# A change to a kernel

A Trainium2 kernel in raw Bass. Each change is traced through the code before it is run; then its result is given, and at the end why.

## The inputs

From the reference program:

~~~python
kernel_name = 'mk_adj_resnorm_d1_adj_r2_8797a3'
_drawn_inputs = setup_inputs
def setup_inputs(seed: int=0):
    np.random.seed(seed)
    _w = jnp.asarray
    def _rec_inputs():
        import jax
        import jax.numpy as jnp
        _gk = jax.random.key(seed)
        x = -0.0002928 + 1 * jax.random.normal(jax.random.fold_in(_gk, 1), (8, 1024, 128), jnp.float32)
        _w = (1.0 + jnp.arange(1024, dtype=jnp.float32)) ** (-0.5)
        _w = _w / _w.mean()
        _pij = jnp.clip(0.0078125 * _w[:, None] * _w[None, :], 0.0, 1.0)
        _a = jax.random.uniform(jax.random.fold_in(_gk, 2), (8, 1024, 1024)) < _pij
        _af = _a.astype(jnp.float32)
        adj = _af
        _nm = jnp.ones((8, 1024), dtype=bool)
        nodemask = jnp.where(_nm, 1.0, 0.0).astype(jnp.float32)
        return (x, adj, nodemask)
    x, adj, nodemask = _rec_inputs()
    def _L0_gnn_setup():
        import jax, jax.numpy as jnp
        import numpy as np
        B, N, C, L = (32, 512, 128, 4)
        def _gru_cell(m, h, w_ih, w_hh, b_ih, b_hh):
            gx = m @ w_ih.T + b_ih
            gh = h @ w_hh.T + b_hh
            xr, xz, xn = jnp.split(gx, 3, axis=-1)
            hr, hz, hn = jnp.split(gh, 3, axis=-1)
            r = jax.nn.sigmoid(xr + hr)
            z = jax.nn.sigmoid(xz + hz)
            n = jnp.tanh(xn + r * hn)
            return (1.0 - z) * n + z * h
        key = jax.random.key(seed)
        ks = jax.random.split(key, 8)
        x = jax.random.normal(ks[0], (B, N, C), dtype=jnp.float32)
        adj = jax.random.randint(ks[1], (B, N, N), 0, 2).astype(jnp.float32)
        mask = jnp.ones((B, N), dtype=jnp.float32)
        s = 1.0 / np.sqrt(C)
        weight = jax.random.uniform(ks[2], (L, C, C), minval=-s, maxval=s, dtype=jnp.float32)
        w_ih = jax.random.uniform(ks[3], (L, 3 * C, C), minval=-s, maxval=s, dtype=jnp.float32)
        w_hh = jax.random.uniform(ks[4], (L, 3 * C, C), minval=-s, maxval=s, dtype=jnp.float32)
        b_ih = jax.random.uniform(ks[5], (L, 3 * C), minval=-s, maxval=s, dtype=jnp.float32)
        b_hh = jax.random.uniform(ks[6], (L, 3 * C), minval=-s, maxval=s, dtype=jnp.float32)
        return {'x': x, 'adj': adj, 'mask': mask, 'weight': weight, 'w_ih': w_ih, 'w_hh': w_hh, 'b_ih': b_ih, 'b_hh': b_hh}
    _L0_gnn_all = _L0_gnn_setup()
    _L0_gnn_in = {k: v for k, v in _L0_gnn_all.items() if k in ('weight', 'w_ih', 'w_hh', 'b_ih', 'b_hh')}
    del _L0_gnn_all
    return {'x': x, 'adj': adj, 'nodemask': nodemask, 'L0_gnn_weight': _L0_gnn_in['weight'], 'L0_gnn_w_ih': _L0_gnn_in['w_ih'], 'L0_gnn_w_hh': _L0_gnn_in['w_hh'], 'L0_gnn_b_ih': _L0_gnn_in['b_ih'], 'L0_gnn_b_hh': _L0_gnn_in['b_hh']}
def setup_inputs(seed=0):
    import zlib
    import numpy as np
    out = dict(_drawn_inputs(seed))
    spreads = {}
    factors = {}
    for name, (base, spread) in spreads.items():
        noise = np.random.default_rng([zlib.crc32(name.encode()), seed]).standard_normal(out[name].shape)
        drawn = base * np.exp(spread * noise) if base else spread * noise
        out[name] = jnp.asarray(drawn.astype(out[name].dtype))
    for name, factor in factors.items():
        out[name] = (out[name] * factor).astype(out[name].dtype)
    return out
~~~

## The kernel

This version passes the check below. Parts that the changes do not touch are left out, as marked.

~~~python
from contextlib import ExitStack
import concourse.bass as bass
from concourse import mybir
F32 = mybir.dt.float32
F32R = mybir.dt.float32r
I32 = mybir.dt.int32
ALU = mybir.AluOpType
ACT = mybir.ActivationFunctionType
AX = mybir.AxisListType
P = 128
EPS = 1e-5
def gnn_kernel(nc, x, adj, nodemask, weight, w_ih, w_hh, b_ih, b_hh, out):
    B, N, C = x.shape
    L = weight.shape[0]
    NB = N // P
    H = N // 2
    HB = NB // 2
    G = 3
    PAIRS = B // 2
    STEPS = 2 * L
    HS = 2 * STEPS
    HS_IN = HS - 4
    LOWBITS = 0xFFF
    ctx = ExitStack()
    with ctx:
        def sb(name, shape, dt=F32):
            return ctx.enter_context(nc.sbuf_tensor(name, shape, dt))
        def sem(name):
            return ctx.enter_context(nc.semaphore(name))
        adj_hi = sb("adj_hi", [P, 2, NB, N], F32R)
# ... lines 31 to 33 left out
        nat_hi = sb("nat_hi", [P, 2, NB, C], F32R)
        nat_lo = sb("nat_lo", [P, 2, NB, C], F32R)
        hT = sb("hT", [P, 2, N])
# ... lines 37 to 40 left out
        work = sb("work", [P, 4, 2, H])
        r_sb, z_sb, t_sb, n_sb = (work[:, i] for i in range(4))
        wx_hi = sb("wx_hi", [P, L, G * C], F32R)
        wx_lo = sb("wx_lo", [P, L, G * C], F32R)
        wh_hi = sb("wh_hi", [P, L, G * C], F32R)
        wh_lo = sb("wh_lo", [P, L, G * C], F32R)
        ident = sb("ident", [P, P])
        ones = sb("ones", [P, P])
        rows = sb("rows", [P, 2, P])
        bias = sb("bias", [P, 2, L * G])
        bsum = sb("bsum", [P, L * G])
        mask = sb("mask", [P, B * NB])
        low = sb("low", [P, N], I32)
        lowf = sb("lowf", [P, 1])
        flag = sb("flag", [P, 1], I32)
# ... lines 56 to 60 left out
        p_S = [ctx.enter_context(nc.psum_tensor(f"p_S{h}", [P, H], F32)) for h in range(2)]
        p_r = ctx.enter_context(nc.psum_tensor("p_r", [P, H], F32))
        p_z = ctx.enter_context(nc.psum_tensor("p_z", [P, H], F32))
        p_hn = ctx.enter_context(nc.psum_tensor("p_hn", [P, H], F32))
        p_xn = ctx.enter_context(nc.psum_tensor("p_xn", [P, H], F32))
        p_tr = [ctx.enter_context(nc.psum_tensor(f"p_tr{h}", [P, HB, P], F32)) for h in range(2)]
        p_start = [[p_S[0], p_S[1], p_r, p_z], [p_hn, p_xn, p_tr[0], p_tr[1]]]
        def flat(t):
            return t[:, :] if len(t.shape) == 2 else t[:, :, :].rearrange("p a b -> p (a b)")
        w_nat = work[:, 0].rearrange("p a b -> p (a b)")[:, 0:L * C].rearrange("p (l d) -> p l d", l=L)
        wih_nat = work[:, 1:3].rearrange("p a b c -> p (a b c)")[:, 0:L * G * C].rearrange("p (q d) -> p q d", q=L * G)
        whh_nat = hT[:, :, :].rearrange("p a b -> p (a b)")[:, 0:L * G * C].rearrange("p (q d) -> p q d", q=L * G)
        wT = y[:, 0].rearrange("p a b -> p (a b)")[:, 0:L * C]
        wihT = y[:, 1].rearrange("p a b -> p (a b)")[:, 0:2 * G * C]
        ident_zero = sem("ident_zero")
        ident_made = sem("ident_made")
        rows_in = sem("rows_in")
        w_in = sem("w_in")
        start_tr = sem("start_tr")
        start_copied = sem("start_copied")
        start_joined = sem("start_joined")
        start_hi = sem("start_hi")
        start_lo = sem("start_lo")
        rows_tr = sem("rows_tr")
        rows_out = sem("rows_out")
        adj_loaded = [sem(f"adj_loaded{j}") for j in range(NB)]
        adj_ready = sem("adj_ready")
        adj_checked = sem("adj_checked")
        low_zero = sem("low_zero")
        x_loaded = [sem(f"x_loaded{s}") for s in range(2)]
        y_loaded = [sem(f"y_loaded{s}") for s in range(2)]
        out_stored = [sem(f"out_stored{s}") for s in range(2)]
        xnat_hi = sem("xnat_hi")
        xnat_lo = sem("xnat_lo")
# ... lines 95 to 97 left out
        s_done = sem("s_done")
# ... lines 99 to 104 left out
        r_act = sem("r_act")
# ... lines 106 to 122 left out
        y_normed = sem("y_normed")
        low_masked = sem("low_masked")
        low_red = sem("low_red")
        low_sum = sem("low_sum")
        flag_made = sem("flag_made")
# ... lines 128 to 144 left out
        CHAIN = 5
# ... lines 146 to 148 left out
        out_v = out.rearrange("b (j p) c -> b p j c", p=P)
        def pairs(eng, body):
            body(0, True, False)
            with eng.Fori(1, PAIRS - 1) as p:
                body(p, False, False)
            body(PAIRS - 1, False, True)
        def general(eng, body, stores=False):
            eng.wait_ge(flag_made, 1)
            with eng.If(eng.value_load(flag[0:1, 0:1], min_val=0, max_val=1) != 0):
                with eng.Fori(0, B) as b:
                    body(b)
                if stores:
                    eng.wait_ge(out_stored[1], 16 * (PAIRS + B))
        def half(h):
            return slice(h * H, (h + 1) * H)
        block = ctx.enter_context(nc.Block())
        @block.sync
        def _(sp):
            sp.dma_start(w_nat, weight.rearrange("l p d -> p l d")).then_inc(w_in, 16)
            sp.dma_start(wih_nat, w_ih.rearrange("l (q p) d -> p (l q) d", p=P)).then_inc(w_in, 16)
            sp.dma_start(whh_nat, w_hh.rearrange("l (q p) d -> p (l q) d", p=P)).then_inc(w_in, 16)
            sp.dma_start(rows[0:L * G, 0, :], b_ih.rearrange("l (q p) -> (l q) p", p=P)).then_inc(rows_in, 16)
            sp.dma_start(rows[L * G:2 * L * G, 0, :], b_hh.rearrange("l (q p) -> (l q) p", p=P)).then_inc(rows_in, 16)
            sp.dma_start(rows[0:B * NB, 1, :], nodemask.rearrange("b (j p) -> (b j) p", p=P)).then_inc(rows_in, 16)
            sp.dma_start(x_in[:, 0], x_v[0]).then_inc(x_loaded[0], 16)
            for j in range(NB):
                sp.dma_start(adj_in[:, j], adj_v[0, j]).then_inc(adj_loaded[j], 16)
            sp.dma_start(x_in[:, 1], x_v[1]).then_inc(x_loaded[1], 16)
            for j in range(NB):
                sp.wait_ge(adj_ready, j + 1)
                sp.wait_ge(adj_checked, j + 1)
                sp.dma_start(adj_in[:, j], adj_v[1, j]).then_inc(adj_loaded[j], 16)
            def next_adj(p, s):
                for j in range(NB):
                    sp.wait_ge(adj_checked, NB * (2 * p + 1 + s) + j + 1)
                    sp.wait_ge(adj_ready, NB * (2 * p + 1 + s) + j + 1)
                    sp.dma_start(adj_in[:, j], adj_v[2 * p + 2 + s, j]).then_inc(adj_loaded[j], 16)
            def store(p, s):
                sp.wait_ge(y_normed, 2 * p + s + 1)
                sp.dma_start(out_v[2 * p + s], y[:, s]).then_inc(out_stored[s], 16)
            def body(p, first, last):
                if first:
                    sp.wait_ge(start_joined, L)
                else:
                    store(p - 1, 1)
                for s in range(2):
                    if not first:
                        sp.wait_ge(out_stored[s], 16 * p)
                    sp.dma_start(y[:, s], x_v[2 * p + s]).then_inc(y_loaded[s], 16)
                if not last:
                    next_adj(p, 0)
                    for s in range(2):
                        sp.wait_ge(x_tr, 4 * p + 2 * s + 2)
                        sp.wait_ge(xnat_lo, 2 * p + s + 1)
                        sp.dma_start(x_in[:, s], x_v[2 * p + 2 + s]).then_inc(x_loaded[s], 16)
                    next_adj(p, 1)
                store(p, 0)
            pairs(sp, body)
            store(PAIRS - 1, 1)
            for s in range(2):
                sp.wait_ge(out_stored[s], 16 * PAIRS)
            def graph(b):
                sp.dma_start(adj_in[:, :, :], adj_v[b].rearrange("j p n -> p j n")).then_inc(g_loaded, 16)
                sp.dma_start(x_in[:, 0], x_v[b]).then_inc(g_loaded, 16)
                sp.wait_ge(out_stored[1], 16 * PAIRS + 16 * b)
                sp.dma_start(y[:, 0], x_v[b]).then_inc(g_loaded, 16)
                sp.wait_ge(g_normed, b + 1)
                sp.dma_start(out_v[b], y[:, 0]).then_inc(out_stored[1], 16)
            general(sp, graph, stores=True)
        @block.tensor
        def _(pe):
            pe.wait_ge(ident_made, 1)
            pe.wait_ge(w_in, 48)
            for l in range(L):
                pw, pi, ph, pj = p_start[l % 2]
                if l >= 2:
                    pe.wait_ge(start_lo, l - 1)
                nc.tensor.transpose(flat(pw)[:, 0:C], w_nat[:, l], ident[:, :])
                for q in range(G):
                    nc.tensor.transpose(flat(pi)[:, q * C:(q + 1) * C], wih_nat[:, G * l + q], ident[:, :])
                for q in range(G):
                    last = nc.tensor.transpose(flat(ph)[:, q * C:(q + 1) * C], whh_nat[:, G * l + q], ident[:, :])
                last.then_inc(start_tr, 1)
                pe.wait_ge(start_copied, l + 1)
                nc.tensor.matmul(flat(pj)[:, 0:G * C], wT[:, l * C:(l + 1) * C],
                                 wihT[:, (l % 2) * G * C:(l % 2 + 1) * G * C],
                                 start=True, stop=True).then_inc(start_joined, 1)
            pe.wait_ge(start_lo, L)
            pe.wait_ge(rows_in, 48)
            nc.tensor.transpose(p_r[:, 0:2 * L * G], rows[0:2 * L * G, 0, :], ident[0:2 * L * G, 0:2 * L * G])
            nc.tensor.transpose(p_z[:, 0:B * NB], rows[0:B * NB, 1, :], ident[0:B * NB, 0:B * NB]).then_inc(rows_tr, 1)
            pe.wait_ge(rows_out, 2)
            def transpose_x(p, s, first):
                pe.wait_ge(x_loaded[s], 16 * (p + 1))
                for h in range(2):
                    if not first:
                        pe.wait_ge(y_added, 4 * (p - 1) + 2 * s + h + 1)
                    elif s == 1:
                        pe.wait_ge(xT_done, h + 1)
                    for i in range(HB):
                        last = nc.tensor.transpose(p_tr[h][:, i, :], x_in[:, s, h * HB + i], ident[:, :])
                    last.then_inc(x_tr, 1)
            def transpose_h(p, g, h):
                pe.wait_ge(h_new, HS * p + 2 * g + h + 1)
                if g == STEPS - 1:
                    pass
                for i in range(HB):
                    n0 = h * H + i * P
                    last = nc.tensor.transpose(p_tr[h][:, i, :], hT[:, g % 2, n0:n0 + P], ident[:, :])
                last.then_inc(h_tr, 1)
            def aggregate(p, g):
                l, s = divmod(g, 2)
                if l == 0:
                    pe.wait_ge(xnat_lo, 2 * p + s + 1)
                else:
                    pe.wait_ge(nat_split, HS_IN * p + 2 * (g - 2) + 2)
                for h in range(2):
                    for j in range(NB):
                        if l == 0 and h == 0:
                            pe.wait_ge(adj_ready, NB * (2 * p + s) + j + 1)
                        for part in (nat_hi, nat_lo):
                            last = nc.tensor.matmul(p_S[h][:, :], part[:, s, j], adj_hi[:, s, j, half(h)],
                                                    start=(j == 0 and part is nat_hi),
                                                    stop=(j == NB - 1 and part is nat_lo))
                    last.then_inc(s_done, 1)
            def product(bank, w, l, q, v, start, stop):
                w_h, w_l = w
                v_h, v_l = v
                cols = slice(q * C, (q + 1) * C)
                nc.tensor.matmul(bank[:, :], w_h[:, l, cols], v_h, start=start, stop=False)
                nc.tensor.matmul(bank[:, :], w_h[:, l, cols], v_l, start=False, stop=False)
                return nc.tensor.matmul(bank[:, :], w_l[:, l, cols], v_h, start=False, stop=stop)
            def gates(p, g, h, first):
# ... lines 282 to 304 left out
                product(p_z, (wx_hi, wx_lo), l, 1, fed, False, True).then_inc(z_done, 1)
            def transpose_former(p, g, h, first):
                if g == 0:
                    if not first:
                        pe.wait_ge(xT_done, 4 * p + h + 1)
                        transpose_h(p - 1, STEPS - 1, h)
                else:
                    if g == 1:
                        pe.wait_ge(xT_done, 4 * p + 2 + h + 1)
                    else:
                        pe.wait_ge(nat_split, HS_IN * p + 2 * (g - 2) + h + 1)
                    transpose_h(p, g - 1, h)
            def body(p, first, last):
                for g in range(STEPS):
                    if g < 2:
                        transpose_x(p, g, first)
                    aggregate(p, g)
                    for h in range(2):
                        transpose_former(p, g, h, first)
                        gates(p, g, h, first)
            pairs(pe, body)
            for h in range(2):
                pe.wait_ge(y_added, 4 * (PAIRS - 1) + h + 1)
                transpose_h(PAIRS - 1, STEPS - 1, h)
            pe.wait_ge(low_red, 1)
            nc.tensor.matmul(p_r[:, 0:1], ones[:, :], lowf[:, 0:1], start=True, stop=True).then_inc(low_sum, 1)
            def graph(b):
                pe.wait_ge(g_loaded, 48 * b + 48)
                for h in range(2):
                    for i in range(HB):
                        last = nc.tensor.transpose(p_tr[h][:, i, :], x_in[:, 0, h * HB + i], ident[:, :])
                    last.then_inc(g_xtr, 1)
                for l in range(L):
                    if l:
                        pe.wait_ge(g_nat, (L - 1) * b + l)
                    for h in range(2):
                        for j in range(NB):
                            last = nc.tensor.matmul(p_S[h][:, :], x_in[:, 0, j], adj_in[:, j, half(h)],
                                                    start=(j == 0), stop=(j == NB - 1))
                        last.then_inc(g_s, 1)
                    for h in range(2):
                        m = 2 * L * b + 2 * l + h
                        if l == 0:
                            pe.wait_ge(g_xT, 2 * b + h + 1)
                        if l or h:
                            pe.wait_ge(g_dve, CHAIN * m)
                        pe.wait_ge(g_s_out, m + 1)
                        for bank, q, fed, state in ((p_r, 0, True, True), (p_z, 1, True, True),
                                                    (p_hn, 2, False, True), (p_xn, 2, True, False)):
                            terms = []
                            if fed:
                                terms += [(w, g_S[:, half(h)]) for w in (wx_hi, wx_lo)]
                            if state:
                                terms += [(w, hT[:, 0, half(h)]) for w in (wh_hi, wh_lo)]
                            for n, (w, v) in enumerate(terms):
                                last = nc.tensor.matmul(bank[:, :], w[:, l, q * C:(q + 1) * C].bitcast(F32), v,
                                                        start=(n == 0), stop=(n == len(terms) - 1))
                        last.then_inc(g_gates, 1)
                    pe.wait_ge(g_dve, CHAIN * (2 * L * b + 2 * l + 2))
                    for j in range(NB):
                        last = nc.tensor.transpose(p_tr[j // HB][:, j % HB, :], hT[:, 0, j * P:(j + 1) * P], ident[:, :])
                    last.then_inc(g_tr, 1)
            general(pe, graph)
        @block.scalar
        def _(act):
            def copy(dst, src):
                return nc.scalar.activation(dst, src, ACT.Copy)
            for l in range(L):
                pw, pi, ph, pj = p_start[l % 2]
                act.wait_ge(start_tr, l + 1)
                copy(wh_hi[:, l], flat(ph)[:, 0:G * C])
                act.wait_ge(start_joined, l + 1)
                copy(wx_hi[:, l], flat(pj)[:, 0:G * C]).then_inc(start_hi, 1)
            def take_adj(p, s, j):
                act.wait_ge(adj_loaded[j], 16 * (2 * p + s + 1))
                copy(adj_hi[:, s, j], adj_in[:, j]).then_inc(adj_ready, 1)
            def split_x(p, s, first):
                act.wait_ge(x_loaded[s], 16 * (p + 1))
                if not first:
                    act.wait_ge(s_done, HS * (p - 1) + 2 * (STEPS - 2 + s) + 2)
                copy(nat_hi[:, s], x_in[:, s]).then_inc(xnat_hi, 1)
            def take_xT(p, s):
                for h in range(2):
                    act.wait_ge(x_tr, 4 * p + 2 * s + h + 1)
                    copy(hT[:, s, half(h)], flat(p_tr[h]))
                    copy(hT_hi[:, s, half(h)], flat(p_tr[h])).then_inc(xT_hi, 1)
            def take_former(p, g, h):
                act.wait_ge(h_tr, HS * p + 2 * g + h + 1)
                copy(nat_hi[:, g % 2, h * HB:(h + 1) * HB], p_tr[h][:, :, :]).then_inc(nat_hi_made, 1)
            def gate(dst, bank, done, made, func, b, p, k):
                act.wait_ge(done, HS * p + k + 1)
                nc.scalar.activation(dst, bank, func, bias=b).then_inc(made, 1)
            def s_high(p, g, h):
                act.wait_ge(s_done, HS * p + 2 * g + h + 1)
                copy(S_hi[:, h], p_S[h][:, :]).then_inc(s_hi_made, 1)
            def h_high(p, g, h):
                act.wait_ge(h_new, HS * p + 2 * g + h + 1)
                copy(hT_hi[:, g % 2, half(h)], hT[:, g % 2, half(h)]).then_inc(h_hi_made, 1)
            def body(p, first, last):
                for g in range(STEPS):
                    l, s = divmod(g, 2)
                    blocks = {0: ((p, 1), ((), (3, 4), (5, 6), (7,))),
                              STEPS - 2: ((p + 1, 0), ((), (0,), (1,), (2, 3, 4))),
                              STEPS - 1: ((p + 1, 0), ((5,), (6,), (7,), ()))}
                    graph_of, places = blocks.get(g, (None, ((),) * 4))
                    if last and g:
                        places = ((),) * 4
                    def fill(n):
                        for j in places[n]:
                            take_adj(*graph_of, j)
                    if l == 0:
                        take_xT(p, s)
                    s_high(p, g, 0)
                    if 1 <= g <= STEPS - 2:
                        h_high(p, g - 1, 1)
                    if g == 0:
                        split_x(p, 1, first)
                    elif g == STEPS - 1 and not last:
                        split_x(p + 1, 0, False)
                    fill(0)
                    s_high(p, g, 1)
                    if 1 <= g <= STEPS - 2:
                        take_former(p, g - 1, 0)
                    fill(1)
                    for h in range(2):
                        k = 2 * g + h
                        gate(r_sb[:, h], p_r[:, :], r_done, r_act, ACT.Sigmoid, bsum[:, G * l:G * l + 1], p, k)
                        gate(z_sb[:, h], p_z[:, :], z_done, z_act, ACT.Sigmoid, bsum[:, G * l + 1:G * l + 2], p, k)
                        if h == 0 and 1 <= g <= STEPS - 2:
                            take_former(p, g - 1, 1)
                        gate(n_sb[:, h], t_sb[:, h], t_add, n_act, ACT.Tanh, bias[:, 0, G * l + 2:G * l + 3], p, k)
                        if h == 0:
                            fill(2)
                    if l < L - 1:
                        h_high(p, g, 0)
                    fill(3)
                    if g == STEPS - 1 and not last:
                        for j in range(3):
                            take_adj(p + 1, 1, j)
            split_x(0, 0, True)
            for j in range(NB):
                take_adj(0, 0, j)
            for j in range(3):
                take_adj(0, 1, j)
            act.wait_ge(rows_out, 2)
            pairs(act, body)
            def graph(b):
                for h in range(2):
                    act.wait_ge(g_xtr, 2 * b + h + 1)
                    copy(hT[:, 0, half(h)], flat(p_tr[h])).then_inc(g_xT, 1)
                for l in range(L):
                    for h in range(2):
                        act.wait_ge(g_s, 2 * L * b + 2 * l + h + 1)
                        copy(g_S[:, half(h)], p_S[h][:, :]).then_inc(g_s_out, 1)
                    for h in range(2):
                        m = 2 * L * b + 2 * l + h
                        act.wait_ge(g_gates, m + 1)
                        nc.scalar.activation(r_sb[:, 0], p_r[:, :], ACT.Sigmoid, bias=bsum[:, G * l:G * l + 1])
                        nc.scalar.activation(z_sb[:, 0], p_z[:, :], ACT.Sigmoid,
                                             bias=bsum[:, G * l + 1:G * l + 2]).then_inc(g_rz, 1)
                        act.wait_ge(g_dve, CHAIN * m + 2)
                        nc.scalar.activation(n_sb[:, 0], t_sb[:, 0], ACT.Tanh,
                                             bias=bias[:, 0, G * l + 2:G * l + 3]).then_inc(g_n, 1)
            general(act, graph)
        @block.vector
        def _(dve):
            def lo(dst, src, hi):
                return nc.vector.tensor_tensor(dst, src, hi.bitcast(F32), ALU.subtract)
            nc.vector.memset(ones[:, :], 1.0)
            nc.vector.memset(low[:, :], 0).then_inc(low_zero, 1)
            dve.wait_ge(low_zero, 1)
            for l in range(L):
                pw, pi, ph, pj = p_start[l % 2]
                dve.wait_ge(start_tr, l + 1)
                if l >= 2:
                    dve.wait_ge(start_joined, l - 1)
                nc.vector.tensor_copy(wT[:, l * C:(l + 1) * C], flat(pw)[:, 0:C])
                nc.vector.tensor_copy(wihT[:, (l % 2) * G * C:(l % 2 + 1) * G * C],
                                      flat(pi)[:, 0:G * C]).then_inc(start_copied, 1)
                dve.wait_ge(start_hi, l + 1)
                lo(wh_lo[:, l], flat(ph)[:, 0:G * C], wh_hi[:, l])
                lo(wx_lo[:, l], flat(pj)[:, 0:G * C], wx_hi[:, l]).then_inc(start_lo, 1)
            dve.wait_ge(rows_tr, 1)
            nc.vector.tensor_copy(bias[:, :, :].rearrange("p a b -> p (a b)"), p_r[:, 0:2 * L * G]).then_inc(rows_out, 1)
            nc.vector.tensor_copy(mask[:, :], p_z[:, 0:B * NB])
            dve.wait_ge(rows_out, 1)
            nc.vector.tensor_tensor(bsum[:, :], bias[:, 0], bias[:, 1], ALU.add).then_inc(rows_out, 1)
            def check_adj(p, s, j, first=False):
                dve.wait_ge(adj_loaded[j], 16 * (2 * p + s + 1))
                if not (first and s == 0 and j == 0):
                    dve.wait_ge(adj_checked, NB * (2 * p + s) + j)
                nc.vector.tensor_tensor(low[:, :], low[:, :], adj_in[:, j].bitcast(I32),
                                        ALU.bitwise_or).then_inc(adj_checked, 1)
            def split_x(p, s):
                dve.wait_ge(xnat_hi, 2 * p + s + 1)
                lo(nat_lo[:, s], x_in[:, s], nat_hi[:, s]).then_inc(xnat_lo, 1)
            def take_xT(p, s):
                for h in range(2):
                    dve.wait_ge(xT_hi, 4 * p + 2 * s + h + 1)
                    lo(hT_lo[:, s, half(h)], flat(p_tr[h]), hT_hi[:, s, half(h)]).then_inc(xT_done, 1)
            def take_former(p, g, h):
                dve.wait_ge(nat_hi_made, HS_IN * p + 2 * g + h + 1)
                lo(nat_lo[:, g % 2, h * HB:(h + 1) * HB], p_tr[h][:, :, :],
                   nat_hi[:, g % 2, h * HB:(h + 1) * HB]).then_inc(nat_split, 1)
# ... lines 509 to 523 left out
            def wait_stats(p, s, h):
                dve.wait_ge(y_stats, 4 * p + 2 * s + h + 1)
            def moments(s, h):
                for j in range(h * HB, (h + 1) * HB):
                    last = nc.vector.bn_aggr(mv[:, s, j], stats[:, j])
                if h == 1:
                    last.then_inc(y_aggr, 1)
            def variance_eps(p, s):
                dve.wait_ge(y_aggr, 2 * p + s + 1)
                nc.vector.tensor_scalar(vare[:, s], mv[:, s, :, 1], EPS, None, ALU.add).then_inc(var_eps, 1)
            def normalise(p, s):
                dve.wait_ge(rstd_made, 2 * p + s + 1)
                for j in range(NB):
                    last = nc.vector.tensor_scalar(y[:, s, j], y[:, s, j], mv[:, s, j, 0:1], rstd[:, s, j:j + 1],
                                                   ALU.subtract, ALU.mult)
                last.then_inc(y_normed, 1)
            def s_low(p, g, h):
                dve.wait_ge(s_hi_made, HS * p + 2 * g + h + 1)
                lo(S_lo[:, h], p_S[h][:, :], S_hi[:, h]).then_inc(s_split, 1)
            def new_state(p, g, h):
                dve.wait_ge(d_mul, HS * p + 2 * g + h + 1)
                nc.vector.tensor_tensor(hT[:, g % 2, half(h)], n_sb[:, h], t_sb[:, h], ALU.add).then_inc(h_new, 1)
            def h_low(p, g, h):
                dve.wait_ge(h_hi_made, HS_IN * p + 2 * g + h + 1)
                lo(hT_lo[:, g % 2, half(h)], hT[:, g % 2, half(h)], hT_hi[:, g % 2, half(h)]).then_inc(h_split, 1)
            def body(p, first, last):
                checks = [(p, 1, j) for j in range(NB)] + [(p + 1, 0, j) for j in range(NB) if not last]
                def fill(g):
                    if g and checks:
                        check_adj(*checks.pop(0))
                for g in range(STEPS):
# ... lines 555 to 557 left out
                        new_state(p, g - 1, 1)
                    elif not first:
                        new_state(p - 1, STEPS - 1, 1)
                    if l == 0:
                        take_xT(p, s)
                    s_low(p, g, 0)
                    if 1 <= g <= STEPS - 2:
                        h_low(p, g - 1, 1)
                    if g == 0:
                        split_x(p, 1)
# ... lines 568 to 571 left out
                    for h in range(2):
# ... lines 573 to 586 left out
                        dve.wait_ge(t_mul, HS * p + k + 1)
                        nc.vector.tensor_tensor(t_sb[:, h], p_xn[:, :], t_sb[:, h], ALU.add).then_inc(t_add, 1)
                        if h == 0:
                            if ended:
# ... lines 591 to 598 left out
                    if l < L - 1:
                        h_low(p, g, 0)
                    fill(g)
                    if g == 0 and not first:
                        normalise(p - 1, 1)
                    elif g == STEPS - 1:
                        normalise(p, 0)
            split_x(0, 0)
            for j in range(NB):
                check_adj(0, 0, j, True)
            pairs(dve, body)
            new_state(PAIRS - 1, STEPS - 1, 1)
            for h in range(2):
                residual(PAIRS - 1, 1, h)
                wait_stats(PAIRS - 1, 1, h)
                moments(1, h)
            variance_eps(PAIRS - 1, 1)
            normalise(PAIRS - 1, 1)
            dve.wait_ge(adj_checked, B * NB)
            nc.vector.tensor_scalar(low[:, :], low[:, :], LOWBITS, None, ALU.bitwise_and).then_inc(low_masked, 1)
            dve.wait_ge(low_masked, 1)
            nc.vector.tensor_reduce(lowf[:, :], low[:, :], AX.X, ALU.max).then_inc(low_red, 1)
            dve.wait_ge(low_sum, 1)
            nc.vector.tensor_scalar(flag[:, :], p_r[:, 0:1], 0.0, None, ALU.is_gt).then_inc(flag_made, 1)
            def graph(b):
                for l in range(L):
                    for h in range(2):
# ... lines 626 to 630 left out
                        dve.wait_ge(g_dve, CHAIN * m + 1)
                        nc.vector.tensor_tensor(t, p_xn[:, :], t, ALU.add).then_inc(g_dve, 1)
                        dve.wait_ge(g_n, m + 1)
                        nc.vector.tensor_tensor(t, hT[:, 0, half(h)], n, ALU.subtract).then_inc(g_dve, 1)
                        dve.wait_ge(g_dve, CHAIN * m + 3)
                        nc.vector.tensor_tensor(t, z, t, ALU.mult).then_inc(g_dve, 1)
# ... lines 637 to 667 left out
        def _(pool):
            nc.gpsimd.memset(ident[:, :], 0.0).then_inc(ident_zero, 1)
            pool.wait_ge(ident_zero, 1)
            nc.gpsimd.affine_select(out=ident[:, :], in_=ident[:, :], compare_op=ALU.not_equal, fill=1.0,
                                    base=0, pattern=[[-1, P]], channel_multiplier=1).then_inc(ident_made, 1)
            nc.gpsimd.memset(mhalf[:, :], -0.5)
            def inverse_deviation(p, s):
                pool.wait_ge(var_eps, 2 * p + s + 1)
                nc.gpsimd.tensor_tensor(rstd[:, s], vare[:, s], mhalf[:, :], ALU.pow).then_inc(rstd_made, 1)
            def body(p, first, last):
                for g in range(STEPS):
                    l, s = divmod(g, 2)
                    for h in range(2):
                        k = 2 * g + h
                        if h == 1 and g == 0 and not first:
                            inverse_deviation(p - 1, 1)
                        if h == 1 and g == STEPS - 1:
                            inverse_deviation(p, 0)
                        pool.wait_ge(n_act, HS * p + k + 1)
                        nc.gpsimd.tensor_tensor(t_sb[:, h], hT[:, s, half(h)], n_sb[:, h],
                                                ALU.subtract).then_inc(d_sub, 1)
                        pool.wait_ge(d_sub, HS * p + k + 1)
                        nc.gpsimd.tensor_tensor(t_sb[:, h], z_sb[:, h], t_sb[:, h],
                                                ALU.mult).then_inc(d_mul, 1)
            pairs(pool, body)
            inverse_deviation(PAIRS - 1, 1)
            def graph(b):
                pool.wait_ge(g_var, b + 1)
                nc.gpsimd.tensor_tensor(rstd[:, 0], vare[:, 0], mhalf[:, :], ALU.pow).then_inc(g_rstd, 1)
            general(pool, graph)
_INS = ['x', 'adj', 'nodemask', 'L0_gnn_weight', 'L0_gnn_w_ih', 'L0_gnn_w_hh', 'L0_gnn_b_ih', 'L0_gnn_b_hh']
def kernel(**inputs):
# ... lines 700 to 705 left out
    for name in _INS:
        a = _np.ascontiguousarray(inputs[name])
        arrays[f"in_{name}_dram"] = a
        args.append(nc.dram_tensor(f"in_{name}_dram", a.shape, _mybir.dt.from_np(a.dtype), kind="ExternalInput").ap())
    out = nc.dram_tensor("out_0_dram", inputs["x"].shape, _mybir.dt.float32, kind="ExternalOutput").ap()
# ... lines 711 to 714 left out
~~~

## The check

Each version is built for the chip and then run in the instruction-level simulator with its race detector on. The run must end, and the outputs must be finite and agree with the reference within bounds. A version can fail by a data race, a semaphore race, a deadlock, NaN or inf, wrong values, a read of memory that it has not written, or a refusal by the build. The simulator fills memory that was never written with NaN and refuses most reads of bytes that still belong to an earlier tile.

## Change 1, to the kernel above

~~~diff
--- before.py
+++ after.py
@@ -45,8 +45,8 @@
         wh_hi = sb("wh_hi", [P, L, G * C], F32R)
         wh_lo = sb("wh_lo", [P, L, G * C], F32R)
         ident = sb("ident", [P, P])
-        ones = sb("ones", [P, P])
-        rows = sb("rows", [P, 2, P])
+        ones = sb("ones", [P, 1])
+        act_scratch = sb("act_scratch", [P, 1])
         bias = sb("bias", [P, 2, L * G])
         bsum = sb("bsum", [P, L * G])
         mask = sb("mask", [P, B * NB])
@@ -64,18 +64,18 @@
         p_hn = ctx.enter_context(nc.psum_tensor("p_hn", [P, H], F32))
         p_xn = ctx.enter_context(nc.psum_tensor("p_xn", [P, H], F32))
         p_tr = [ctx.enter_context(nc.psum_tensor(f"p_tr{h}", [P, HB, P], F32)) for h in range(2)]
-        p_start = [[p_S[0], p_S[1], p_r, p_z], [p_hn, p_xn, p_tr[0], p_tr[1]]]
+        p_start = [(p_S[0], p_S[1], p_hn), (p_r, p_z, p_xn)]
         def flat(t):
-            return t[:, :] if len(t.shape) == 2 else t[:, :, :].rearrange("p a b -> p (a b)")
-        w_nat = work[:, 0].rearrange("p a b -> p (a b)")[:, 0:L * C].rearrange("p (l d) -> p l d", l=L)
-        wih_nat = work[:, 1:3].rearrange("p a b c -> p (a b c)")[:, 0:L * G * C].rearrange("p (q d) -> p q d", q=L * G)
-        whh_nat = hT[:, :, :].rearrange("p a b -> p (a b)")[:, 0:L * G * C].rearrange("p (q d) -> p q d", q=L * G)
-        wT = y[:, 0].rearrange("p a b -> p (a b)")[:, 0:L * C]
-        wihT = y[:, 1].rearrange("p a b -> p (a b)")[:, 0:2 * G * C]
+            return t[:, :, :].rearrange("p a b -> p (a b)")
+        places_start = [work[:, 0:2].rearrange("p a b c -> p (a b c)")[:, 0:N], hT[:, 1],
+                        y[:, 0].rearrange("p a b -> p (a b)"), y[:, 1].rearrange("p a b -> p (a b)")]
+        w_nat = [t[:, 0:(1 + 2 * G) * C].rearrange("p (q d) -> p q d", d=C) for t in places_start]
+        w_tr = work[:, 2].rearrange("p a b -> p (a b)")[:, 0:2 * (1 + G) * C].rearrange("p (l d) -> p l d", l=2)
+        bias_rows, mask_rows = (t[:, N - P:N] for t in places_start[0:2])
         ident_zero = sem("ident_zero")
         ident_made = sem("ident_made")
         rows_in = sem("rows_in")
-        w_in = sem("w_in")
+        w_in = [sem(f"w_in{l}") for l in range(L)]
         start_tr = sem("start_tr")
         start_copied = sem("start_copied")
         start_joined = sem("start_joined")
@@ -87,6 +87,7 @@
         adj_ready = sem("adj_ready")
         adj_checked = sem("adj_checked")
         low_zero = sem("low_zero")
+        ones_made = sem("ones_made")
         x_loaded = [sem(f"x_loaded{s}") for s in range(2)]
         y_loaded = [sem(f"y_loaded{s}") for s in range(2)]
         out_stored = [sem(f"out_stored{s}") for s in range(2)]
@@ -153,6 +154,7 @@
                 body(p, False, False)
             body(PAIRS - 1, False, True)
         def general(eng, body, stores=False):
+            eng.wait_ge(y_normed, B)
             eng.wait_ge(flag_made, 1)
             with eng.If(eng.value_load(flag[0:1, 0:1], min_val=0, max_val=1) != 0):
                 with eng.Fori(0, B) as b:
@@ -164,12 +166,15 @@
         block = ctx.enter_context(nc.Block())
         @block.sync
         def _(sp):
-            sp.dma_start(w_nat, weight.rearrange("l p d -> p l d")).then_inc(w_in, 16)
-            sp.dma_start(wih_nat, w_ih.rearrange("l (q p) d -> p (l q) d", p=P)).then_inc(w_in, 16)
-            sp.dma_start(whh_nat, w_hh.rearrange("l (q p) d -> p (l q) d", p=P)).then_inc(w_in, 16)
-            sp.dma_start(rows[0:L * G, 0, :], b_ih.rearrange("l (q p) -> (l q) p", p=P)).then_inc(rows_in, 16)
-            sp.dma_start(rows[L * G:2 * L * G, 0, :], b_hh.rearrange("l (q p) -> (l q) p", p=P)).then_inc(rows_in, 16)
-            sp.dma_start(rows[0:B * NB, 1, :], nodemask.rearrange("b (j p) -> (b j) p", p=P)).then_inc(rows_in, 16)
+            def load_layer(l):
+                sp.dma_start(w_nat[l][:, 0], weight[l]).then_inc(w_in[l], 16)
+                sp.dma_start(w_nat[l][:, 1:1 + G], w_ih[l].rearrange("(q p) d -> p q d", p=P)).then_inc(w_in[l], 16)
+                sp.dma_start(w_nat[l][:, 1 + G:], w_hh[l].rearrange("(q p) d -> p q d", p=P)).then_inc(w_in[l], 16)
+            for l in range(L):
+                load_layer(l)
+            sp.dma_start(bias_rows[0:L * G], b_ih.rearrange("l (q p) -> (l q) p", p=P)).then_inc(rows_in, 16)
+            sp.dma_start(bias_rows[L * G:2 * L * G], b_hh.rearrange("l (q p) -> (l q) p", p=P)).then_inc(rows_in, 16)
+            sp.dma_start(mask_rows[0:B * NB], nodemask.rearrange("b (j p) -> (b j) p", p=P)).then_inc(rows_in, 16)
             sp.dma_start(x_in[:, 0], x_v[0]).then_inc(x_loaded[0], 16)
             for j in range(NB):
                 sp.dma_start(adj_in[:, j], adj_v[0, j]).then_inc(adj_loaded[j], 16)
@@ -188,7 +193,7 @@
                 sp.dma_start(out_v[2 * p + s], y[:, s]).then_inc(out_stored[s], 16)
             def body(p, first, last):
                 if first:
-                    sp.wait_ge(start_joined, L)
+                    sp.wait_ge(start_tr, L)
                 else:
                     store(p - 1, 1)
                 for s in range(2):
@@ -218,26 +223,31 @@
         @block.tensor
         def _(pe):
             pe.wait_ge(ident_made, 1)
-            pe.wait_ge(w_in, 48)
-            for l in range(L):
-                pw, pi, ph, pj = p_start[l % 2]
+            def transpose_weights(l):
+                pi, ph, pj = p_start[l % 2]
+                pe.wait_ge(w_in[l], 48)
                 if l >= 2:
                     pe.wait_ge(start_lo, l - 1)
-                nc.tensor.transpose(flat(pw)[:, 0:C], w_nat[:, l], ident[:, :])
+                nc.tensor.transpose(pj[:, G * C:(G + 1) * C], w_nat[l][:, 0], ident[:, :])
                 for q in range(G):
-                    nc.tensor.transpose(flat(pi)[:, q * C:(q + 1) * C], wih_nat[:, G * l + q], ident[:, :])
+                    nc.tensor.transpose(pi[:, q * C:(q + 1) * C], w_nat[l][:, 1 + q], ident[:, :])
                 for q in range(G):
-                    last = nc.tensor.transpose(flat(ph)[:, q * C:(q + 1) * C], whh_nat[:, G * l + q], ident[:, :])
+                    last = nc.tensor.transpose(ph[:, q * C:(q + 1) * C], w_nat[l][:, 1 + G + q], ident[:, :])
                 last.then_inc(start_tr, 1)
+            def join_weights(l):
+                pi, ph, pj = p_start[l % 2]
                 pe.wait_ge(start_copied, l + 1)
-                nc.tensor.matmul(flat(pj)[:, 0:G * C], wT[:, l * C:(l + 1) * C],
-                                 wihT[:, (l % 2) * G * C:(l % 2 + 1) * G * C],
+                nc.tensor.matmul(pj[:, 0:G * C], w_tr[:, l % 2, 0:C], w_tr[:, l % 2, C:],
                                  start=True, stop=True).then_inc(start_joined, 1)
+            transpose_weights(0)
+            for l in range(L):
+                if l + 1 < L:
+                    transpose_weights(l + 1)
+                join_weights(l)
             pe.wait_ge(start_lo, L)
             pe.wait_ge(rows_in, 48)
-            nc.tensor.transpose(p_r[:, 0:2 * L * G], rows[0:2 * L * G, 0, :], ident[0:2 * L * G, 0:2 * L * G])
-            nc.tensor.transpose(p_z[:, 0:B * NB], rows[0:B * NB, 1, :], ident[0:B * NB, 0:B * NB]).then_inc(rows_tr, 1)
-            pe.wait_ge(rows_out, 2)
+            nc.tensor.transpose(p_hn[:, 0:2 * L * G], bias_rows[0:2 * L * G], ident[0:2 * L * G, 0:2 * L * G])
+            nc.tensor.transpose(p_xn[:, 0:B * NB], mask_rows[0:B * NB], ident[0:B * NB, 0:B * NB]).then_inc(rows_tr, 1)
             def transpose_x(p, s, first):
                 pe.wait_ge(x_loaded[s], 16 * (p + 1))
                 for h in range(2):
@@ -256,8 +266,20 @@
                     n0 = h * H + i * P
                     last = nc.tensor.transpose(p_tr[h][:, i, :], hT[:, g % 2, n0:n0 + P], ident[:, :])
                 last.then_inc(h_tr, 1)
-            def aggregate(p, g):
+            def aggregate(p, g, first):
                 l, s = divmod(g, 2)
+                if first and l == 0:
+                    pe.wait_ge(xnat_lo, s + 1)
+                    for j in range(NB):
+                        pe.wait_ge(adj_ready, NB * s + j + 1)
+                        for h in range(2):
+                            nc.tensor.matmul(p_S[h][:, :], nat_hi[:, s, j], adj_hi[:, s, j, half(h)],
+                                             start=(j == 0), stop=False)
+                            last = nc.tensor.matmul(p_S[h][:, :], nat_lo[:, s, j], adj_hi[:, s, j, half(h)],
+                                                    start=False, stop=(j == NB - 1))
+                            if j == NB - 1:
+                                last.then_inc(s_done, 1)
+                    return
                 if l == 0:
                     pe.wait_ge(xnat_lo, 2 * p + s + 1)
                 else:
@@ -318,16 +340,19 @@
                 for g in range(STEPS):
                     if g < 2:
                         transpose_x(p, g, first)
-                    aggregate(p, g)
+                    aggregate(p, g, first)
+                    if g == 0 and first:
+                        pe.wait_ge(rows_out, 2)
                     for h in range(2):
                         transpose_former(p, g, h, first)
                         gates(p, g, h, first)
             pairs(pe, body)
+            pe.wait_ge(low_red, 1)
+            pe.wait_ge(r_act, HS * PAIRS)
+            nc.tensor.matmul(p_r[0:1, 0:1], lowf[:, 0:1], ones[:, 0:1], start=True, stop=True).then_inc(low_sum, 1)
             for h in range(2):
                 pe.wait_ge(y_added, 4 * (PAIRS - 1) + h + 1)
                 transpose_h(PAIRS - 1, STEPS - 1, h)
-            pe.wait_ge(low_red, 1)
-            nc.tensor.matmul(p_r[:, 0:1], ones[:, :], lowf[:, 0:1], start=True, stop=True).then_inc(low_sum, 1)
             def graph(b):
                 pe.wait_ge(g_loaded, 48 * b + 48)
                 for h in range(2):
@@ -369,12 +394,16 @@
         def _(act):
             def copy(dst, src):
                 return nc.scalar.activation(dst, src, ACT.Copy)
+            act.wait_ge(ones_made, 1)
+            nc.scalar.activation(act_scratch[:, :], ones[:, :], ACT.Sigmoid)
+            def split_weights(l):
+                pi, ph, pj = p_start[l % 2]
+                act.wait_ge(start_tr, l + 1)
+                copy(wh_hi[:, l], ph[:, 0:G * C])
+                act.wait_ge(start_joined, l + 1)
+                copy(wx_hi[:, l], pj[:, 0:G * C]).then_inc(start_hi, 1)
             for l in range(L):
-                pw, pi, ph, pj = p_start[l % 2]
-                act.wait_ge(start_tr, l + 1)
-                copy(wh_hi[:, l], flat(ph)[:, 0:G * C])
-                act.wait_ge(start_joined, l + 1)
-                copy(wx_hi[:, l], flat(pj)[:, 0:G * C]).then_inc(start_hi, 1)
+                split_weights(l)
             def take_adj(p, s, j):
                 act.wait_ge(adj_loaded[j], 16 * (2 * p + s + 1))
                 copy(adj_hi[:, s, j], adj_in[:, j]).then_inc(adj_ready, 1)
@@ -403,7 +432,8 @@
             def body(p, first, last):
                 for g in range(STEPS):
                     l, s = divmod(g, 2)
-                    blocks = {0: ((p, 1), ((), (3, 4), (5, 6), (7,))),
+                    blocks = {0: ((p, 1), ((), (0, 1), (2, 3, 4), (5, 6, 7)) if first
+                                  else ((), (3, 4), (5, 6), (7,))),
                               STEPS - 2: ((p + 1, 0), ((), (0,), (1,), (2, 3, 4))),
                               STEPS - 1: ((p + 1, 0), ((5,), (6,), (7,), ()))}
                     graph_of, places = blocks.get(g, (None, ((),) * 4))
@@ -412,7 +442,7 @@
                     def fill(n):
                         for j in places[n]:
                             take_adj(*graph_of, j)
-                    if l == 0:
+                    if l == 0 and not (first and g == 0):
                         take_xT(p, s)
                     s_high(p, g, 0)
                     if 1 <= g <= STEPS - 2:
@@ -442,10 +472,9 @@
                         for j in range(3):
                             take_adj(p + 1, 1, j)
             split_x(0, 0, True)
+            take_xT(0, 0)
             for j in range(NB):
                 take_adj(0, 0, j)
-            for j in range(3):
-                take_adj(0, 1, j)
             act.wait_ge(rows_out, 2)
             pairs(act, body)
             def graph(b):
@@ -470,23 +499,29 @@
         def _(dve):
             def lo(dst, src, hi):
                 return nc.vector.tensor_tensor(dst, src, hi.bitcast(F32), ALU.subtract)
-            nc.vector.memset(ones[:, :], 1.0)
+            nc.vector.memset(ones[:, :], 1.0).then_inc(ones_made, 1)
             nc.vector.memset(low[:, :], 0).then_inc(low_zero, 1)
             dve.wait_ge(low_zero, 1)
-            for l in range(L):
-                pw, pi, ph, pj = p_start[l % 2]
+            def copy_weights(l):
+                pi, ph, pj = p_start[l % 2]
                 dve.wait_ge(start_tr, l + 1)
                 if l >= 2:
                     dve.wait_ge(start_joined, l - 1)
-                nc.vector.tensor_copy(wT[:, l * C:(l + 1) * C], flat(pw)[:, 0:C])
-                nc.vector.tensor_copy(wihT[:, (l % 2) * G * C:(l % 2 + 1) * G * C],
-                                      flat(pi)[:, 0:G * C]).then_inc(start_copied, 1)
+                nc.vector.tensor_copy(w_tr[:, l % 2, 0:C], pj[:, G * C:(G + 1) * C])
+                nc.vector.tensor_copy(w_tr[:, l % 2, C:], pi[:, 0:G * C]).then_inc(start_copied, 1)
+            copy_weights(0)
+            for l in range(L):
+                pi, ph, pj = p_start[l % 2]
+                if l == 0:
+                    copy_weights(1)
                 dve.wait_ge(start_hi, l + 1)
-                lo(wh_lo[:, l], flat(ph)[:, 0:G * C], wh_hi[:, l])
-                lo(wx_lo[:, l], flat(pj)[:, 0:G * C], wx_hi[:, l]).then_inc(start_lo, 1)
+                lo(wh_lo[:, l], ph[:, 0:G * C], wh_hi[:, l])
+                lo(wx_lo[:, l], pj[:, 0:G * C], wx_hi[:, l]).then_inc(start_lo, 1)
+                if l + 2 < L:
+                    copy_weights(l + 2)
             dve.wait_ge(rows_tr, 1)
-            nc.vector.tensor_copy(bias[:, :, :].rearrange("p a b -> p (a b)"), p_r[:, 0:2 * L * G]).then_inc(rows_out, 1)
-            nc.vector.tensor_copy(mask[:, :], p_z[:, 0:B * NB])
+            nc.vector.tensor_copy(bias[:, :, :].rearrange("p a b -> p (a b)"), p_hn[:, 0:2 * L * G]).then_inc(rows_out, 1)
+            nc.vector.tensor_copy(mask[:, :], p_xn[:, 0:B * NB])
             dve.wait_ge(rows_out, 1)
             nc.vector.tensor_tensor(bsum[:, :], bias[:, 0], bias[:, 1], ALU.add).then_inc(rows_out, 1)
             def check_adj(p, s, j, first=False):
@@ -546,6 +581,11 @@
             def h_low(p, g, h):
                 dve.wait_ge(h_hi_made, HS_IN * p + 2 * g + h + 1)
                 lo(hT_lo[:, g % 2, half(h)], hT[:, g % 2, half(h)], hT_hi[:, g % 2, half(h)]).then_inc(h_split, 1)
+            def mask_low():
+                dve.wait_ge(adj_checked, B * NB)
+                nc.vector.tensor_scalar(low[:, :], low[:, :], LOWBITS, None, ALU.bitwise_and).then_inc(low_masked, 1)
+                dve.wait_ge(low_masked, 1)
+                nc.vector.tensor_reduce(lowf[:, :], low[:, :], AX.X, ALU.max).then_inc(low_red, 1)
             def body(p, first, last):
                 checks = [(p, 1, j) for j in range(NB)] + [(p + 1, 0, j) for j in range(NB) if not last]
                 def fill(g):
@@ -558,9 +598,11 @@
                         new_state(p, g - 1, 1)
                     elif not first:
                         new_state(p - 1, STEPS - 1, 1)
-                    if l == 0:
+                    if l == 0 and not (first and g == 0):
                         take_xT(p, s)
                     s_low(p, g, 0)
+                    if g < 2 and not first:
+                        normalise(p - 1, g)
                     if 1 <= g <= STEPS - 2:
                         h_low(p, g - 1, 1)
                     if g == 0:
@@ -599,27 +641,23 @@
                     if l < L - 1:
                         h_low(p, g, 0)
                     fill(g)
-                    if g == 0 and not first:
-                        normalise(p - 1, 1)
-                    elif g == STEPS - 1:
-                        normalise(p, 0)
+                    if last and g == STEPS // 2:
+                        mask_low()
             split_x(0, 0)
+            take_xT(0, 0)
             for j in range(NB):
                 check_adj(0, 0, j, True)
             pairs(dve, body)
             new_state(PAIRS - 1, STEPS - 1, 1)
+            dve.wait_ge(low_sum, 1)
+            nc.vector.tensor_scalar(flag[0:1, :], p_r[0:1, 0:1], 0.0, None, ALU.is_gt).then_inc(flag_made, 1)
             for h in range(2):
                 residual(PAIRS - 1, 1, h)
                 wait_stats(PAIRS - 1, 1, h)
                 moments(1, h)
             variance_eps(PAIRS - 1, 1)
-            normalise(PAIRS - 1, 1)
-            dve.wait_ge(adj_checked, B * NB)
-            nc.vector.tensor_scalar(low[:, :], low[:, :], LOWBITS, None, ALU.bitwise_and).then_inc(low_masked, 1)
-            dve.wait_ge(low_masked, 1)
-            nc.vector.tensor_reduce(lowf[:, :], low[:, :], AX.X, ALU.max).then_inc(low_red, 1)
-            dve.wait_ge(low_sum, 1)
-            nc.vector.tensor_scalar(flag[:, :], p_r[:, 0:1], 0.0, None, ALU.is_gt).then_inc(flag_made, 1)
+            for s in range(2):
+                normalise(PAIRS - 1, s)
             def graph(b):
                 for l in range(L):
                     for h in range(2):
@@ -679,16 +717,16 @@
                     l, s = divmod(g, 2)
                     for h in range(2):
                         k = 2 * g + h
-                        if h == 1 and g == 0 and not first:
-                            inverse_deviation(p - 1, 1)
-                        if h == 1 and g == STEPS - 1:
-                            inverse_deviation(p, 0)
                         pool.wait_ge(n_act, HS * p + k + 1)
                         nc.gpsimd.tensor_tensor(t_sb[:, h], hT[:, s, half(h)], n_sb[:, h],
                                                 ALU.subtract).then_inc(d_sub, 1)
                         pool.wait_ge(d_sub, HS * p + k + 1)
                         nc.gpsimd.tensor_tensor(t_sb[:, h], z_sb[:, h], t_sb[:, h],
                                                 ALU.mult).then_inc(d_mul, 1)
+                    if g == 0 and not first:
+                        inverse_deviation(p - 1, 1)
+                    elif g == STEPS - 1:
+                        inverse_deviation(p, 0)
             pairs(pool, body)
             inverse_deviation(PAIRS - 1, 1)
             def graph(b):
~~~

### Trace

1. Hunks in order (B=8, N=1024, C=128, L=4, NB=8, H=512, G=3, PAIRS=4, STEPS=8, HS=16).
- `ones` becomes [P,1]; `rows` goes; `act_scratch` is new.
- `p_start` becomes two triples; `w_nat[l]` lies in work[:,0:2], hT[:,1], y[:,0], y[:,1]; `w_tr` in work[:,2]; bias and mask rows in columns 896:1024 of the first two places; `w_in` per layer.
- New semaphore `ones_made`.
- `general` waits `y_normed >= B`.
- SP loads per layer; the first body waits `start_tr` instead of `start_joined`.
- PE weight start is pipelined; row transposes go to p_hn, p_xn; the `rows_out` wait moves.
- `aggregate` gets a first-pair branch with j outermost.
- The flag matmul moves earlier, output p_r[0:1,0:1].
- ACT: a dummy Sigmoid, graph-1 adjacency moved into g=0, `take_xT(0,0)` hoisted.
- DVE: `copy_weights`, `mask_low`, `normalise` moved to g<2 of the next pair, flag moved.
- POOL: `inverse_deviation` moved after the h loop.

2. Layout. Each w_nat takes 7·128=896 columns, rows take 896:1024, so no overlap. `w_tr` is 2·512=1024 columns, the whole of work[:,2]. pj holds the join in 0:384 and the transposed weight in 384:512, one bank of 512 fp32. The flag matmul has lowf [128,1] stationary, ones [128,1] moving, a 1×1 sum into PSUM, which is a legal shape. SBUF use shrinks.

3. Start pipeline: can it lock? PE order: T0, T1, J0, T2 (start_lo≥1), J1, T3 (start_lo≥2), J2, J3. DVE order: copy0, copy1, lo0 (start_hi≥1), copy2 (start_tr≥3, start_joined≥1), lo1, copy3, lo2, lo3. J0 needs start_copied 1; ACT's wx_hi(0) follows J0; lo0 gives start_lo 1; T2 gives start_tr 3; copy2 runs. J1 needs only copy1. The same pattern carries l=2,3 to start_lo 4.

4. Start banks: is any bank shared by two engines? After start_tr=l+1 ACT reads ph, DVE reads pj and pi, all different banks. J(l) writes pj after `start_copied`, carried by the second DVE copy of an in-order queue. ACT reads pj after start_joined, DVE's lo after start_hi. T(l+2) rewrites the set after start_lo=l+1. `w_tr[l%2]` is rewritten after `start_joined, l-1`, its previous reader. SP overwrites y after start_tr=4, when T2 and T3 have read w_nat[2], w_nat[3]; wT no longer lives in y.

5. Hoisted `take_xT(0,0)`. PE reaches `transpose_x(0,0)` with no `rows_out` wait; it writes p_tr, which the start no longer uses. ACT writes hT[:,0], outside the staging in hT[:,1]. hT[:,1] is written at g=1 after x_tr≥3, issued after the mask transpose. `aggregate` writes p_S after `start_lo, L`. p_hn and p_xn are next written in `gates`, behind `pe.wait_ge(rows_out, 2)`.

6. First-pair aggregate and adjacency counts. The two groups use separate banks p_S[0], p_S[1], each with start at j=0; s_done rises by 2 as before. ACT still takes (0,0,0..7) then (0,1,0..7), so adj_ready counts match. At g=0 `fill(1)` takes (0,1,0): its DMA needs adj_ready 1 and adj_checked 1, the latter from DVE's `check_adj(0,0,j)` before its body, so it arrives.

7. `normalise` move, the counts. DVE now calls `normalise(p-1, 0)` at g=0 and `normalise(p-1, 1)` at g=1 of pair p. y_normed reaches 2p−1 at g=0 and 2p at g=1, the values `store` waits for; only the time changes. `normalise(0,0)` needs rstd_made 1, which POOL gives at the end of g=7 of pair 0, after var_eps 1. `normalise(0,1)` needs rstd_made 2, given after POOL's g=0 of pair 1. The call sites of `variance_eps` are left out.

8. Does SP now block loads that pair 1 needs before y_normed arrives? SP body(0): y loads, `next_adj(0,0)` (graph 2), x loads for graphs 2 and 3, `next_adj(0,1)` (graph 3), then `store(0,0)`. All of pair 1's x and adjacency are issued before the store, provided next_adj(0,1) finishes: j waits adj_checked and adj_ready ≥ 16+j+1, up to 24. adj_ready 24 comes in pair 0's g=7. adj_checked: 8 before the body, then `checks` holds 16 entries, popped by `fill(g)` for g≥1; further `fill` calls are in left-out lines. The passing SP order had the same wait ahead of the store, and the printed diff removes no check, so DVE's checks do not depend on the store. `store(0,0)` passes at pair 1 g=0 after `s_low(1,0,0)`, which needs x and adj of graph 2, already loaded.

9. SP body(1): `store(0,1)` waits y_normed 2, given at pair 1 g=1 after s_low(1,1,0). That needs graph 3's x and adjacency, issued in body(0), and g=0 of pair 1 finished. Then y reloads follow out_stored 16. `residual(1,s)` needs them only after g=6. `next_adj(1,0)` loads graph 4, needed by ACT at g=6 and by DVE's checks after the 8 entries (1,1,j). With 16 checks over g=1..7, the (2,0,j) entries come no earlier than the middle steps, after normalise at g=1. No cycle.

10. Is y safe while the normalise is late? `residual(0,1,h)` runs during pair 1's g=0 (after PE's `transpose_h(p-1,7,h)`), and normalise(0,1) at g=1 is behind rstd_made 2, hence behind var_eps 2 and the moments. `residual(0,0)` precedes var_eps 1. mv and rstd are per s; rstd[:,0] is rewritten at g=7 of pair 1 after var_eps 3, which DVE issues long after normalise(0,0). Outside the general path, `stats` is read only by `moments`.

11. POOL `inverse_deviation(p,0)` after g=7's h loop waits var_eps 2p+1. Before, it waited ahead of h=1 of g=7, so DVE produced it without d_mul(7,1); waiting later adds no cycle. The same holds for (p−1,1) at g=0.

12. Flag. `mask_low` at g=4 of the last pair waits adj_checked 64. The last pair has 8 checks, all issued by DVE itself. The printed `fill(g)` at line 601 alone gives 7 per pair, yet a middle pair must issue 16 for the passing total of 64, so at least 3 calls per step exist (2·7=14<16), unless some are conditional. At 3 per step, g=1..4 offers 12 ≥ 8; at the bare average of 16/7 it offers about 9. The left-out lines decide the exact number; the count favours 64 by g=4.

13. Flag matmul on p_r: `r_act ≥ 64` covers ACT's last read of p_r, and PE's own writes precede it in order. DVE reads p_r after low_sum; PE next writes p_r only inside `general`, after flag_made. DVE's `low_sum` wait follows new_state(3,7,1), while PE's matmul needs only low_red and r_act. `ones` reaches PE through low_red, far down the DVE queue. flag[0:1] is the only part read; adj is 0/1, so the sum is 0 and the general path is skipped. y_normed reaches 8 with the final two normalises; `store(3,0)` waits 7, satisfied there.

14. Weighing. No printed line gives a certain fault. The possible ones, in order: a self-deadlock in `mask_low` if fewer than 8 checks precede it, and an ordering gap in the left-out body. The riskiest new access is the flag matmul into p_r, closed by `pe.wait_ge(r_act, HS * PAIRS)`. The forecast is a pass.

Verdict before the run: it passes the check (chance of passing: 66 in 100).

### Result

The version passed the check.

## Why change 1 passed

A near version failed with a data race:

~~~text
PsumBankConflict: PSUM bank conflict (core 0): Activation READ(p_S1) and the earlier DVE READ(p_S1) both use PSUM bank 1, partitions 0-31, and nothing orders them: the earlier instruction is DVE instruction #3 and engine Activation is only synchronized with DVE instructions through #1.
Prior Instruction I-4180 : DVE TensorCopy wait:S[start_tr]>=1 out=[dt.float32@work_set+2048:[[4096, 128], [1, 128]]] in=[dt.float32@p_S1_set+384:[[512, 128], [1, 128]]] 
Current Instruction I-3264 : ACT Activation wait:S[start_tr]>=1 out=[dt.float32r@wh_hi_set:[[1536, 128], [1, 384]]] in=[dt.float32@p_S1_set:[[512, 128], [1, 384]], 0, 1, 0] func=ActivationFunctionType.Copy 
~~~

From that version to this one:

~~~diff
--- before.py
+++ after.py
@@ -229,5 +229,5 @@
                 if l >= 2:
                     pe.wait_ge(start_lo, l - 1)
-                nc.tensor.transpose(ph[:, G * C:(G + 1) * C], w_nat[l][:, 0], ident[:, :])
+                nc.tensor.transpose(pj[:, G * C:(G + 1) * C], w_nat[l][:, 0], ident[:, :])
                 for q in range(G):
                     nc.tensor.transpose(pi[:, q * C:(q + 1) * C], w_nat[l][:, 1 + q], ident[:, :])
@@ -508,5 +508,5 @@
                 if l >= 2:
                     dve.wait_ge(start_joined, l - 1)
-                nc.vector.tensor_copy(w_tr[:, l % 2, 0:C], ph[:, G * C:(G + 1) * C])
+                nc.vector.tensor_copy(w_tr[:, l % 2, 0:C], pj[:, G * C:(G + 1) * C])
                 nc.vector.tensor_copy(w_tr[:, l % 2, C:], pi[:, 0:G * C]).then_inc(start_copied, 1)
             copy_weights(0)
~~~

The tightest spot is the weight start, where four PSUM banks per layer become three, so the transposed `weight[l]` must share a bank. The rule comes from the Trainium skill, "PSUM — Partial Sum Buffer": two engines on one bank × quadrant collide, read against read and at disjoint columns included. The message agrees.

The near version put that block in `ph[:, G * C:(G + 1) * C]`. For l=0, `ph` is p_S1. DVE's I-4180 reads 128 columns from 384, ACT's I-3264 reads columns 0:384, and each waits only on `start_tr>=1`, so neither engine waits for the other. ACT knows DVE through #1, likely the `ones` memset, by way of `ones_made`.

This version uses `pj[:, G * C:(G + 1) * C]`. After `start_tr`, ACT reads `ph` while DVE reads `pj` and `pi`. ACT first touches `pj` behind `act.wait_ge(start_joined, l + 1)`; the join matmul waits `pe.wait_ge(start_copied, l + 1)`, raised by the second DVE copy. DVE returns to `ph` and `pj` behind `dve.wait_ge(start_hi, l + 1)`, and PE rewrites the set behind `pe.wait_ge(start_lo, l - 1)`. The join's `start=True` clears bits only, and columns 384:512 were already copied. On the chip: not run.

The trace in hindsight. Step 4 decided it: ACT on `ph`, DVE on `pj` and `pi`, the join behind `start_copied`. Step 14 ranked the flag matmul riskiest; the near failure lay in the start banks.

One loose claim, in step 9: "`residual(1,s)` needs them only after g=6". Slot 1's residual follows `transpose_h(p - 1, STEPS - 1, h)`, so it runs after g=7, in pair 2's g=0; "after g=6" is true of both slots, but tight for slot 0 alone. The conclusion stands. Step 7's "The call sites of `variance_eps` are left out" is too broad: `variance_eps(PAIRS - 1, 1)` is printed, and only the calls in the loop body are left out.

Steps 7, 8, 9, 10, 11 and 12 rested on left-out DVE body lines; step 12's 12 and 9 checks were estimates. The run ending settles that `adj_checked` reaches 64 at `mask_low` and that the later `normalise` closes no cycle with SP's stores, in the simulator.

To carry over. When a change packs more PSUM results into fewer banks, list for each bank which engines read it after each semaphore. Two engines released by the same wait, with nothing else ordering them, collide on one bank × quadrant even as readers of disjoint columns, so a packed block can go in a bank whose other reader is already chained behind the first.
